# A change to a kernel

A Trainium2 kernel in raw Bass. Each change is traced through the code before it is run; then its result is given, and at the end why.

## The inputs

From the reference program:

~~~python
kernel_name = 'mk_adaln_attn_ffn_d1_seqx_r4_448bc6'
~~~

The reference program's inputs, by name, type and shape:

~~~text
x: float32 [32, 64, 1024]
itok_B_3_7: int32 [32]
itok_B_6_15: int32 [32]
L0_cond_weight: float32 [8, 1024, 1024]
L0_attn_w_qkv: float32 [3072, 1024]
L0_attn_q_ln_w: float32 [1024]
L0_attn_q_ln_b: float32 [1024]
L0_attn_k_ln_w: float32 [1024]
L0_attn_k_ln_b: float32 [1024]
L0_attn_w_out: float32 [1024, 1024]
L0_cond2_base_weight: float32 [1024, 1024]
L0_cond2_base_bias: float32 [1024]
L0_cond2_lora_A_w: float32 [32, 16, 1024]
L0_cond2_lora_B_w: float32 [32, 1024, 16]
L0_ffn_W: float32 [1024, 1024]
L0_ffn_b: float32 [1024]
L0_ffn_A: float32 [64, 1024]
L0_ffn_B: float32 [1024, 64]
L0_ffn_gate_w: float32 [4, 1024]
L0_ffn_gate_b: float32 [4]
~~~

## The kernel

This version passes the check below. Parts that the changes do not touch are left out, as marked.

~~~python
from contextlib import ExitStack
from functools import partial
import numpy as np
import concourse.bass as bass
from concourse import mybir
ALU = mybir.AluOpType
ACT = mybir.ActivationFunctionType
AX_X = mybir.AxisListType.X
F32 = mybir.dt.float32
F32R = mybir.dt.float32r
I32 = mybir.dt.int32
P = 128
# ... lines 13 to 15 left out
QUARTERS = 4
RAW_SLOTS = 6
Q, K, V, O, G, F = range(6)
def adaln_attention_ffn(nc, x, ids_expert, ids_lora, w_cond, w_qkv, q_w, q_b, k_w, k_b, w_out,
                        w_base, b_base, lora_a, lora_b, w_ffn, b_ffn, ffn_a, ffn_b, gate_w, gate_b, out):
    B, S, D = x.shape
    E = w_cond.shape[0]
    KC = D // P
    NT = B * S // P
    PAIRS = NT // 2
    HEADS = 32
    DH = D // HEADS
    QO = D // QUARTERS
    OB = QO // P
    HC = KC // 2
    SQ = 32
    NB = P // SQ
    PASSES = 2 * QUARTERS
    STEPS = PASSES * NT
    PACK = 8
    RANK = lora_a.shape[1]
    N_LORA = lora_a.shape[0]
    MAXR = ffn_a.shape[0]
    NG = gate_w.shape[0]
    AG = MAXR + NG
    R2 = 2 * RANK
    FCH = (D + AG) // 3
# ... lines 43 to 49 left out
    assert OB == 2 and E * OB == NT and KC == 2 * HC
# ... lines 51 to 55 left out
    wc_rows = w_cond.rearrange("e (q ob p) (h i) -> q h e ob p i", q=QUARTERS, p=P, h=2)
    wq_rows = w_qkv[0:D, :].rearrange("(o p) (h i) -> o h p i", p=P, h=2)
    x_halves = x.rearrange("b s d -> (b s) d").rearrange("(t p) (h i) -> t h p i", p=P, h=2)
    w_rows = {Q: w_qkv[0:D, :], K: w_qkv[D:2 * D, :], V: w_qkv[2 * D:3 * D, :], O: w_out, G: w_ffn}
    base_cols = w_base.rearrange("(k p) (i n) -> i p k n", p=P, n=P)
    lora_b_rows = lora_b.rearrange("n (o p) r -> n p o r", p=P)
    ffn_b_rows = ffn_b.rearrange("(o p) r -> p o r", p=P)
# ... lines 63 to 69 stand in the diff
    b_d = nc.dram_tensor("b_d", (FW,), F32).ap()
    act_src = {Q: cT_d, K: cT_d, V: cT_d, O: tr_d[V], F: tr_d[O]}
    with ExitStack() as ctx:
        def sb(name, shape, dt=F32, scope=ctx):
            return scope.enter_context(nc.sbuf_tensor(name, shape, dt))
        def sem(name):
            return ctx.enter_context(nc.semaphore(name))
        def sem2(name):
            return [sem(f"{name}{u}") for u in range(2)]
        ident = sb("ident", [P, P])
        ids_sb = sb("ids_sb", [1, 2 * B], I32)
        ids_pack = sb("ids_pack", [1, B // PACK], I32)
        ln_cols = sb("ln_cols", [P, 4, KC * NB])
# ... lines 83 to 88 left out
        cond = ExitStack()
        wc = [sb(f"wc{h}", [P, E, HC, 2, QO], F32R, cond) for h in range(2)]
        x_st = sb("x_st", [P, 3, HC, 2, 2, S], F32R, cond)
        over_w = sb("over_w", [P, 2 * KC * (D + FX) + HEADS * S - 4 * E * HC * QO - 3 * HC * 2 * P], F32, cond)
        x_in = sb("x_in", [P, 3, HC, P], F32, cond)
        over_act = sb("over_act", [P, 5 * D - 3 * HC * P], F32, cond)
        x_tr = sb("x_tr", [P, 3, HC, P], F32, cond)
# ... lines 96 to 102 stand in the diff
        w0_hi = sb("w0_hi", [P, KC, D], F32R, early)
        w0_lo = sb("w0_lo", [P, KC, D], F32R, early)
        alibi = sb("alibi", [P, HEADS, S], F32, early)
# ... lines 106 to 118 left out
        w_hi = {Q: w0_hi, K: w1_hi, V: w0_hi, O: w1_hi, G: wg_hi, F: w1_hi}
        w_lo = {Q: w0_lo, K: w1_lo, V: w0_lo, O: w1_lo, G: wg_lo, F: w1_lo}
        act_raw = sb("act_raw", [P, 2, KC, P])
# ... lines 122 to 156 left out
        wps = [bank("wps0"), bank("wps1")]
        xps = [bank(f"xps{n}") for n in range(4)]
        acc3 = [acc[0], acc[1], wps[0]]
        ids_packed = sem("ids_packed")
        ids_in, ident_ready, cols_in, cols_scaled, consts_ready = (
            sem(n) for n in ("ids_in", "ident_ready", "cols_in", "cols_scaled", "consts_ready"))
        x_loaded, xT_stored, xT_loaded = ([sem(f"{n}{r}") for r in range(3)] for n in ("x_loaded", "xT_stored", "xT_loaded"))
        x_turned = sem("x_turned")
# ... lines 165 to 173 stand in the diff
        acc_done = [sem2(f"acc_done{c}_") for c in range(3)]
        acc_free = [sem(f"acc_free{c}") for c in range(3)]
        stats_step, var_ready, std_ready, ln_scaled = (sem(n) for n in ("stats_step", "var_ready", "std_ready", "ln_scaled"))
        nat_ready, turned, tr_ready, tr_stored = (sem2(n) for n in ("nat_ready", "turned", "tr_ready", "tr_stored"))
        q_loaded, k_loaded, scores_done, scores_biased, max_ready, shifted, exp_ready, sum_ready, rsum_ready, probs_ready, pT_done = (
            sem(n) for n in ("q_loaded", "k_loaded", "scores_done", "scores_biased", "max_ready", "shifted",
                             "exp_ready", "sum_ready", "rsum_ready", "probs_ready", "pT_done"))
        pT_ready, pT_used = sem2("pT_ready"), sem2("pT_used")
        alibi_step, v_spread = sem("alibi_step"), sem("v_spread")
        res_loaded, out_stored = (sem2(n) for n in ("res_loaded", "out_stored"))
        mask_ready, bb_in, wb_loaded, bias_cleared, bias_add_in, bias_step, bias_col_ready, bias_stored, bias_row_in = (
            sem(n) for n in ("mask_ready", "bb_in", "wb_loaded", "bias_cleared", "bias_add_in", "bias_step",
                             "bias_col_ready", "bias_stored", "bias_row_in"))
        la_loaded, gl_loaded, fb_loaded = sem2("la_loaded"), sem2("gl_loaded"), sem2("fb_loaded")
        ident_r_ready, comb_hi, g_stored = (sem(n) for n in ("ident_r_ready", "comb_hi", "g_stored"))
        la_ready = sem("la_ready")
        u_done, u_masked, u_step, u_split, uT_done, u_ready = (
            sem(n) for n in ("u_done", "u_masked", "u_step", "u_split", "uT_done", "u_ready"))
        la_hi_ready, la_lo_ready = sem("la_hi_ready"), sem("la_lo_ready")
# ... lines 193 to 201 stand in the diff
                eng.sem_inc(counter, 1)
        def over_steps(main, tail):
            for i in range(STEPS):
                main(i)
                if i >= 2 and place(i - 2)[1]:
                    tail(i - 2)
        def place(i):
            n, t = divmod(i, NT)
            return n // 2, n % 2, t, t % 2
        def c_tiles(i):
            q, _, t, _ = place(i)
            return PAIRS * q + t // 2
        def wc_blocks(i):
            n, t = divmod(i, NT)
            if t >= NT - 2:
                return ()
# ... lines 218 to 224 stand in the diff
                o, h = divmod(b, 2)
                return tuple(w[:, HC * h:HC * (h + 1), o * P:(o + 1) * P] for w in (w0_hi, w0_lo))
            e, ob = divmod(b, OB)
            return tuple(wc[n % 2][:, e, :, a, ob * P:(ob + 1) * P] for a in range(2))
        def over_phases(eng, before, main, prep, tail, mid):
            for p in (Q, K, V, O):
# ... lines 231 to 240 left out
                if p != O:
# ... lines 242 to 260 left out
        def over_last(eng, main, tail):
# ... lines 262 to 267 left out
            with eng.Fori(0, PAIRS - 2) as j:
                pair(j)
            pair(PAIRS - 2)
            main(NT - 1, PAIRS - 1, 1)
            tail(NT - 2, PAIRS - 1, 0)
            tail(NT - 1, PAIRS - 1, 1)
        def uses(p, i):
            return PAIRS * min(p, G) + (GT // 2 if p == F else 0) + i
        def tiles_before(p):
            return NT * min(p, G) + (GT if p == F else 0)
# ... lines 278 to 284 stand in the diff
            return slice(0, R2 + FCH) if c == 0 else slice(R2 + c * FCH, R2 + (c + 1) * FCH)
        def last_part(c, first=0, end=FCH):
            off = R2 if c == 0 else 0
            return acc3[c][:, off + first:off + end]
        def nothing(*_):
# ... lines 290 to 294 left out
        def _(sp):
# ... lines 296 to 298 left out
            def load_columns(n):
                with nc.allow_non_contiguous_dma(reason="layer norm weights by square"):
                    for a in range(NB):
                        sp.dma_start(ln_cols[a * SQ:(a + 1) * SQ, n, :],
                                     (q_w, q_b, k_w, k_b)[n].rearrange("(m j) -> j m", j=SQ)).then_inc(cols_in, 16)
            def load_squares(dst, rows, loaded):
                for b, part in enumerate(rows):
                    sp.dma_start(dst[b * SQ:(b + 1) * SQ, :].rearrange("i (k a j) -> i k a j", k=KC, a=NB), part).then_inc(loaded, 16)
            def load_block(g):
# ... lines 308 to 312 left out
                rows = wq_rows[b // 2, b % 2, :, :] if n == PASSES else wc_rows[n // 2, n % 2, b // OB, b % OB, :, :]
                sp.dma_start(wc_raw[:, g % RAW_SLOTS, :, :].rearrange("p k n -> p (k n)"), rows).then_inc(wc_loaded[g % RAW_SLOTS], 16)
            def load_x(i):
                if i >= 3:
                    sp.wait_ge(x_turned, i - 2)
                _, h, t, _ = place(i)
                sp.dma_start(x_in[:, i % 3, :, :].rearrange("p k n -> p (k n)"), x_halves[t, h, :, :]).then_inc(x_loaded[i % 3], 16)
            def store_xT(i):
                _, h, t, u = place(i)
                sp.wait_ge(x_copied[u], i // 2 + 1)
                sp.dma_start(xT_d[t, :, HC * h:HC * (h + 1), :], x_tr[:, i % 3, :, :]).then_inc(xT_stored[i % 3], 16)
            def load_xT(i):
# ... lines 325 to 337 stand in the diff
                if i + 4 < 2 * NT:
                    load_x(i + 4)
                if i + 2 < 2 * NT:
                    store_xT(i + 2)
                if 2 * NT <= i + 5 < STEPS:
                    load_xT(i + 5)
                for g in wc_blocks(i):
                    load_block(g + RAW_SLOTS)
                if 0 <= i - 3 * NT < 4:
                    load_columns(i - 3 * NT)
                if i == STEPS - NT:
                    load_w(K, 0)
                if i == STEPS - 8:
                    for w in range(2):
                        load_act(Q, w, 0, w)
            def load_w(p, b):
                if not (p == K and isinstance(b, int) and b == 0):
# ... lines 355 to 358 left out
                elif p == O:
                    for g in range(4):
                        src = w_out.rearrange("n (c g d) -> n g c d", g=4, d=DH)[bass.ds(b * P, P), g, :, :]
                        sp.dma_start(w_raw[:, g * KC * DH:(g + 1) * KC * DH].rearrange("p (c d) -> p c d", d=DH), src).then_inc(w_loaded, 16)
                else:
                    squares = w_rows[p][bass.ds(b * P, P), :].rearrange("(a i) (k b j) -> b i k a j", i=SQ, k=KC, j=SQ)
                    load_squares(w_raw[:, :], [squares[n, :, :, :, :] for n in range(NB)], w_loaded)
            def load_act(p, t, i, u):
                sp.wait_ge(act_lo_ready[u], uses(p, i))
                if p == Q and isinstance(t, int) and t < 2:
                    sp.wait_ge(x_turned, 2 * NT)
                    sp.wait_ge(cT_stored[u], 16 * (PAIRS * (QUARTERS - 1) + 1) + 1)
                if p == O:
                    sp.wait_ge(tr_stored[u], 16 * (uses(V, i) + 1) + 1)
                if p == F:
                    sp.wait_ge(tr_stored[u], 16 * (uses(O, i) + 1) + 1)
                if p == G:
                    if t in COLUMN_TILES:
                        sp.dma_start(act_raw[:, u, :, :], base_cols[COLUMN_TILES[t], :, :, :]).then_inc(act_loaded[u], 16)
                        return
                    for n in range(P // RANK):
                        adapter = sp.value_load(ids_sb[0:1, bass.ds(B + P // RANK * ADAPTER_TILES[t] + n, 1)], min_val=0, max_val=N_LORA - 1)
# ... lines 381 to 388 stand in the diff
            def turned_tile(src, t):
                squares = src[bass.ds(t, 1), :, :].rearrange("o (a j) (k b i) -> b j (o k) a i", j=SQ, k=KC, i=SQ)
                return [squares[n, :, :, :, :] for n in range(NB)]
            def load_lora_a(t):
                adapters = [sp.value_load(ids_sb[0:1, bass.ds(B + 2 * t + s, 1)], min_val=0, max_val=N_LORA - 1) for s in range(2)]
                if isinstance(t, int) and t == 0:
                    for w in range(2):
                        sp.wait_ge(tr_stored[w], 16 * uses(O, PAIRS) + 1)
                else:
                    sp.wait_ge(la_ready, t)
                for s, n in enumerate(adapters):
                    squares = lora_a[bass.ds(n, 1), :, :].rearrange("a r (k b j) -> b (a r) k j", b=NB, j=SQ)
                    for b in range(NB):
                        sp.dma_start(la_sq[b * SQ + s * RANK:b * SQ + (s + 1) * RANK, :, :], squares[b, :, :, :]).then_inc(la_loaded[s], 16)
# ... lines 403 to 426 left out
            def spread_bias():
                sp.wait_ge(bias_stored, 32)
                for w in range(2):
                    sp.wait_ge(tr_stored[w], 16 * uses(O, PAIRS) + 1)
# ... lines 431 to 497 left out
            def tail(p, t, i, u):
                sp.wait_ge(tr_ready[u], uses(p, i) + 2)
                dst = (tr_d[p][bass.ds(t, 1), :, :, :].rearrange("a p k n -> p (a k n)") if p == V
                       else tr_d[p][bass.ds(t, 1), :, :].rearrange("a p d -> p (a d)"))
                sp.dma_start(dst, tr_sb[:, 1 if p == V else u, :, :].rearrange("p k n -> p (k n)")).then_inc(tr_stored[u], 16)
            def tail_last(t, i, u):
                sp.wait_ge(acc_free[2], GT + t + 2)
# ... lines 505 to 518 left out
            for u in range(2):
                sp.wait_ge(cT_stored[u], 16 * QUARTERS * PAIRS + 1)
            over_phases(sp, nothing, main, prep, tail, nothing)
            over_combine(sp, main_combine, tail)
            over_last(sp, main_last, tail_last)
            for u in range(2):
                sp.wait_ge(out_stored[u], 16 * PAIRS + 1)
                sp.wait_ge(tr_stored[u], 16 * PAIRS * 4 + 1)
# ... lines 527 to 529 left out
        def _(pe):
            start(pe, from_one_pe)
            pe.wait_ge(ident_ready, 2)
            def turn_x(i):
# ... lines 534 to 559 stand in the diff
                if s == 0 and i >= 2:
                    pe.wait_ge(c_summed, 2 * i - 2)
                for k in range(HC):
                    for a in range(2):
                        last = nc.tensor.matmul(acc[u][:, s * QO:(s + 1) * QO], x_st[:, i % 3, k, s, :, :].rearrange("p a n -> p (a n)"),
                                                wc[h][:, bass.ds(e, 1), k, a, :].rearrange("p e n -> p (e n)"),
                                                start=(k == 0 and a == 0), stop=(k == HC - 1 and a == 1))
                if s:
                    last.then_inc(cpair_done, 1)
            def step(i):
                nonlocal packed
                if i + 2 < 2 * NT:
                    turn_x(i + 2)
                if 2 * i % PACK == 0:
                    pe.reg_mov(word, packs[2 * i % B // PACK])
                    packed = pe.snap(word, min_val=0, max_val=E ** PACK - 1)
# ... lines 576 to 582 stand in the diff
                    if s < len(late):
                        turn_block(late[s])
            packed = None
            word = pe.alloc_register("word")
            for g in range(NT):
                turn_block(g)
                if g in (NT // 2, NT // 2 + 2):
                    turn_x((g - NT // 2) // 2)
# ... lines 591 to 597 stand in the diff
                rows = AG if isinstance(b, int) and b == KC else P
                extra = 16 if rows == AG else 0
                pe.wait_ge(w_loaded, 16 * loads(p, b) + extra)
                raw = w_raw[0:rows, :]
                for h in range(2):
                    pe.wait_ge(w_lo_ready[h], blocks(p, b))
                    for k in range(4):
                        last = nc.tensor.transpose(wps[h][:, k * P:k * P + rows],
                                                   raw[:, (4 * h + k) * P:(4 * h + k + 1) * P], ident[0:rows, 0:rows])
                    last.then_inc(w_turned[h], 1)
            def turn_u(t, step):
                if step == 6:
                    pe.wait_ge(u_split, t + 1)
                    nc.tensor.transpose(wps[1][:, P:2 * P], u_parts[:, :, :].rearrange("p a r -> p (a r)"), ident[:, :]).then_inc(uT_done, 1)
            def turn_gated(t, step):
                if step == 10:
                    pe.wait_ge(a_ready, 2 * t + 2)
                    nc.tensor.transpose(wps[1][:, 0:P], a_parts[:, :, :].rearrange("p a r -> p (a r)"), ident[:, :]).then_inc(aT_done, 1)
# ... lines 616 to 620 left out
            def turn_ffn_b():
                for w in range(2):
                    pe.wait_ge(fb_loaded[w], 16)
                    pe.wait_ge(tr_ready[w], uses(O, PAIRS) + 1)
                for r in range(2):
                    for o in range(4):
                        last = nc.tensor.transpose(xps[2 + r][:, o * P:(o + 1) * P], ffn_b_nat[:, 4 * r + o, :], ident[:, :])
                last.then_inc(fb_turned, 1)
            def scores_all(t, i, u):
                pe.wait_ge(q_loaded, 16 * NB * (t + 1))
                pe.wait_ge(k_loaded, 16 * NB * (t + 1))
                if isinstance(t, int) and t == 0:
                    for w in range(2):
                        pe.wait_ge(tr_ready[w], uses(V, 0) + 1)
                else:
                    pe.wait_ge(scores_biased, 4 * t + 1)
                    for w in range(2):
                        pe.wait_ge(pT_ready[w], 2 * t + 1)
                for half in range(2):
                    if half and not (isinstance(t, int) and t == 0):
                        pe.wait_ge(tr_ready[1 - u], uses(V, i + u) + 1)
                    for c in range(KC):
                        for g in (2 * half, 2 * half + 1):
                            rows = slice(DH * g, DH * g + DH)
                            for s in range(2):
                                last = nc.tensor.matmul(xps[g][s * S:(s + 1) * S, c * S:(c + 1) * S],
                                                        q_in[rows, c, s * S:(s + 1) * S], k_in[rows, c, s * S:(s + 1) * S],
                                                        start=True, stop=True)
                            if c == KC - 1:
                                last.then_inc(scores_done, 1)
            def turn_probs(t, g):
                pe.wait_ge(probs_ready, 4 * t + g + 1)
                pe.wait_ge(pT_ready[g % 2], 2 * t + g // 2 + 1)
                for n in range(4):
                    h = 8 * g + 2 * n
                    last = nc.tensor.transpose(xps[g % 2][:, n * P:(n + 1) * P],
                                               scores[:, h:h + 2, :].rearrange("p h k -> p (h k)"), ident[:, :])
                last.then_inc(pT_done, 1)
# ... lines 659 to 662 left out
            def products(p, u, c, dst, cols, close, between=nothing):
                done = 0
                for k in range(KC):
                    for n, (a, w) in enumerate(((act_hi, w_hi[p]), (act_hi, w_lo[p]), (act_lo, w_hi[p]))):
                        last = nc.tensor.matmul(dst, a[:, u, k, :], w[:, k, cols], start=(k == 0 and n == 0),
# ... lines 668 to 671 left out
                return last
            def main(p, t, i, u):
# ... lines 674 to 676 left out
                if p == V and not (isinstance(t, int) and t == 0):
                    late = (t - 1, i + u - 1, 1 - u)
                if p == O and isinstance(t, int) and t == 0:
                    late = (NT - 1, PAIRS - 1, 1)
                if late:
# ... lines 682 to 690 stand in the diff
                pe.wait_ge(act_hi_ready[u], uses(G, i) + 1)
                pe.wait_ge(act_lo_ready[u], uses(G, i) + 1)
                if t == 0:
                    pe.wait_ge(ident_r_ready, 1)
                n = COLUMN_TILES.get(t, 0)
                for c in range(3):
                    pe.wait_ge(acc_free[c], (NT * G if c < 2 else 0) + t + 1)
                    first, end = (max(c * FCH, min((c + 1) * FCH, AG + m * P)) for m in (n, n + 1))
                    plain = t not in COLUMN_TILES or first == end
                    last = products(G, u, c, acc3[c][:, 0:FCH], slice(c * FCH, (c + 1) * FCH), True)
                    if not plain:
                        last = nc.tensor.matmul(acc3[c][:, first - c * FCH:end - c * FCH], ident_r[:, :],
                                                ident_r[:, first - AG - n * P:end - AG - n * P],
                                                start=False, stop=True, skip_group_check=True)
                    last.then_inc(acc_done[c][u], 1)
                    if t == GT - 1 and c == 1:
                        turn_ffn_b()
            def main_last(t, i, u):
                pe.wait_ge(act_hi_ready[u], uses(F, i) + 1)
                pe.wait_ge(act_lo_ready[u], uses(F, i) + 1)
# ... lines 711 to 714 left out
                for c in range(3):
                    pe.wait_ge(acc_free[c], (tiles_before(F) if c < 2 else GT) + t + 1)
                    cols = last_cols(c)
                    between = partial((nothing, turn_u, turn_gated)[c], t)
                    last = products(F, u, c, acc3[c][:, 0:cols.stop - cols.start], cols, True, between)
                    if c == 0:
                        last.then_inc(u_done, 1)
# ... lines 722 to 730 left out
                for c in range(3):
                    first = AG if c == 0 else 0
                    for n, w in enumerate((fb_hi, fb_lo)):
                        last = nc.tensor.matmul(last_part(c, first), aT_st[:, :], w[:, 0, c * FCH + first - AG:(c + 1) * FCH - AG],
                                                start=False, stop=(n == 1), skip_group_check=True)
                    last.then_inc(acc_done[c][u], 1)
# ... lines 737 to 739 left out
            def tail(p, t, i, u):
                if p == V:
                    pe.wait_ge(v_spread, t + 1)
                    pe.wait_ge(tr_ready[1 - u], uses(V, i + u) + 1)
                    def weigh_v(g):
                        pe.wait_ge(pT_ready[g % 2], 2 * t + g // 2 + 2)
                        for s in range(2):
                            for n in range(4):
                                hp = 4 * g + n
                                col = hp // 2 % 4 * P + s * S
                                last = nc.tensor.matmul(xps[2 + hp // 8][S * (hp % 2):S * (hp % 2) + S, col:col + S],
                                                        v_bd[:, s, hp, :], pT_sb[:, g % 2, n, s * S:(s + 1) * S], start=True, stop=True)
                        last.then_inc(pT_used[g % 2] if g < 3 else turned[u], 1)
# ... lines 753 to 756 left out
            over_phases(pe, before, main, prep, tail, nothing)
            before(G)
            over_combine(pe, main_combine, tail)
            over_last(pe, main_last, nothing)
        @block.scalar
# ... lines 762 to 772 stand in the diff
                if n >= 2 and b == 0:
                    act.wait_ge(cpair_done, NT * (n - 1))
                nc.scalar.activation(wc_place(g)[0], wc_bank(g)[:, :].rearrange("p (k n) -> p k n", k=HC), ACT.Copy).then_inc(wc_hi_ready, 1)
            def x_hi(i):
                u = i % 2
                if i < 2 * NT:
                    act.wait_ge(x_turned, i + 1)
                    src = xps[2 + u][:, :].rearrange("p (k s n) -> p k s n", s=2, n=S)
                else:
                    act.wait_ge(xT_loaded[i % 3], 16 * len(range(2 * NT + (i - 2 * NT) % 3, i + 1, 3)))
                    src = x_tr[:, i % 3, :, :].rearrange("p k (s n) -> p k s n", s=2)
                if i >= 3:
                    act.wait_ge(cpair_done, i - 2)
                nc.scalar.activation(x_st[:, i % 3, :, :, 0, :], src, ACT.Copy).then_inc(xs_hi_ready, 1)
                if i < 2 * NT and u == 0:
                    if i >= 3:
                        act.wait_ge(xT_stored[i % 3], 16 * (i // 3))
                    nc.scalar.activation(x_tr[:, i % 3, :, :].rearrange("p k n -> p (k n)"), xps[2][:, :], ACT.Copy).then_inc(x_copied[0], 1)
            def low_half(i):
                u = i % 2
                act.wait_ge(cpair_done, i + 1)
                if i >= 1:
                    act.wait_ge(c_summed, 2 * i)
                nc.scalar.activation(c_low[:, :], acc[u][S:P, :], ACT.Copy).then_inc(c_low_ready, 1)
            def step(i):
                if i + 2 < STEPS:
                    x_hi(i + 2)
                late = wc_blocks(i)
                for g in late[:1]:
                    block_hi(g)
                low_half(i)
                for g in late[1:]:
                    block_hi(g)
                if i == STEPS - 3:
                    split_act(Q, 0, 0, 0)
            def split_w(p, b):
# ... lines 809 to 813 left out
                for h in range(2):
                    act.wait_ge(w_turned[h], blocks(p, b) + 1)
                    cols = slice(0, AG) if last_block else bass.ds(off + b * P, P)
                    nc.scalar.activation(w_hi[p][:, 4 * h:4 * h + 4, cols],
                                         wps[h][:, :].rearrange("p (k n) -> p k n", k=4)[:, :, 0:n], ACT.Copy).then_inc(w_hi_ready[h], 1)
# ... lines 819 to 884 left out
            def before_last():
                act.wait_ge(fb_turned, 1)
                for r in range(2):
                    nc.scalar.activation(fb_hi[:, 0, r * 512:(r + 1) * 512], xps[2 + r][:, :], ACT.Copy).then_inc(fb_hi_ready, 1)
            def main_last(t, i, u):
# ... lines 890 to 897 left out
                act.wait_ge(acc_free[2], GT + t + 1)
                nc.scalar.activation(aT_st[:, :], wps[1][:, 0:P], ACT.Copy).then_inc(aT_ready, 1)
            def prep(p, b):
                split_w(p + 1, b)
            def tail(p, t, i, u):
# ... lines 903 to 906 left out
                act.wait_ge(turned[u], uses(p, i) + 2)
                act.wait_ge(tr_stored[1 - u], 16 * uses(p, i + u) + 1)
                for h in range(2):
                    last = nc.scalar.activation(tr_sb[:, 1, 4 * h:4 * h + 4, :].rearrange("p k n -> p (k n)"), xps[2 + h][:, :], ACT.Copy)
                last.then_inc(tr_ready[u], 1)
            def mid(p, t, i, u):
# ... lines 913 to 916 left out
                else:
                    act.wait_ge(turned[1 - u], uses(V, i + u) + 1)
                for c in range(2):
                    act.wait_ge(acc_free[c], NT * V + t + 2)
                heads = v_nat[:, :].rearrange("p (a two g d) -> p g a two d", two=2, g=4, d=DH)
                for s in range(2):
                    pairs = v_bd[:, s, :, :].rearrange("p (g m) d -> p g m d", g=4)
                    for two in range(2):
                        last = nc.scalar.activation(pairs[two * S:(two + 1) * S, :, :, two * DH:(two + 1) * DH],
                                                    heads[s * S:(s + 1) * S, :, :, two, :], ACT.Copy)
                last.then_inc(v_spread, 1)
            nc.scalar.activation(std_rstd[:, 0:1], eps_col[:, 0:1], ACT.Copy)
            for g in range(NT):
# ... lines 930 to 938 stand in the diff
            over_last(act, main_last, nothing)
        @block.vector
        def _(dve):
            start(dve, from_one_dve)
# ... lines 943 to 948 left out
            def block_lo(g):
                dve.wait_ge(wc_hi_ready, g + 1)
                hi, lo = wc_place(g)
# ... lines 952 to 957 stand in the diff
                        dve.wait_ge(x_copied[0], i // 2 + 1)
# ... lines 959 to 965 stand in the diff
                    nc.vector.tensor_copy(x_tr[:, i % 3, :, :].rearrange("p k n -> p (k n)"), xps[3][:, :]).then_inc(x_copied[1], 1)
            def add_halves(i, s):
                q, h, t, u = place(i)
                dve.wait_ge(c_low_ready, i + 1)
                if h:
                    dve.wait_ge(c_turned[u], c_tiles(i) + 1)
                    dst = c_sum[s * S:(s + 1) * S, u, :]
                else:
                    if q:
# ... lines 975 to 980 stand in the diff
            def step(i):
                if i + 2 < STEPS:
                    x_lo(i + 2)
# ... lines 984 to 989 stand in the diff
                    block_lo(g)
                if i == STEPS - 2:
                    first_act_lo()
            for g in range(NT):
                block_lo(g)
                if g in (NT // 2, NT // 2 + 2):
                    x_lo((g - NT // 2) // 2)
            over_steps(step, nothing)
# ... lines 998 to 1004 stand in the diff
                for h in range(2):
                    dve.wait_ge(w_hi_ready[h], blocks(p, b) + 1)
                    cols = slice(0, AG) if last_block else bass.ds(off + b * P, P)
                    nc.vector.tensor_tensor(w_lo[p][:, 4 * h:4 * h + 4, cols],
                                            wps[h][:, :].rearrange("p (k n) -> p k n", k=4)[:, :, 0:n],
                                            w_hi[p][:, 4 * h:4 * h + 4, cols].bitcast(F32), ALU.subtract).then_inc(w_lo_ready[h], 1)
            def clip_v(t, i, u, c):
                if not (isinstance(t, int) and t == 0):
                    dve.wait_ge(v_spread, t)
                else:
                    dve.wait_ge(tr_stored[0], 16 * uses(V, 0) + 1)
                dve.wait_ge(acc_done[c][u], uses(V, i) + 1)
                nc.vector.tensor_scalar(v_nat[:, c * 512:(c + 1) * 512], acc[c][:, :], CLIP, -CLIP, ALU.min, ALU.max).then_inc(acc_free[c], 1)
            def bias_max(t, g):
                n, part = 4 * t + g, scores[:, 8 * g:8 * g + 8, :]
                dve.wait_ge(scores_done, n + 1)
                nc.vector.tensor_tensor(part, xps[g][:, :].rearrange("p (h k) -> p h k", k=S), alibi[:, 8 * g:8 * g + 8, :], ALU.add).then_inc(scores_biased, 1)
                dve.wait_ge(scores_biased, n + 2)
# ... lines 1023 to 1031 left out
            def softmax(t, clip):
                if isinstance(t, int) and t == 0:
                    dve.wait_ge(alibi_step, HEADS + 5)
                    for w in range(2):
                        dve.wait_ge(tr_ready[w], uses(V, 0) + 1)
                        dve.wait_ge(turned[w], uses(V, 0) + 1)
# ... lines 1038 to 1047 left out
            def turn_out(p, i, u):
                dve.wait_ge(tr_stored[u], 16 * uses(p, i) + 1)
                nc.vector.transpose(tr_sb[:, u, :, :].rearrange("p k n -> p (k n)"), nat[:, u, :]).then_inc(turned[u], 1)
                if p == O:
                    dve.wait_ge(turned[u], uses(p, i) + 2)
                    dve.sem_inc(tr_ready[u], 1)
            def turn_w(p, b):
                dve.wait_ge(w_loaded, 16 * loads(p, b))
                for h in range(2):
                    dve.wait_ge(w_lo_ready[h], blocks(p, b))
                    nc.vector.transpose(wps[h][:, :], w_raw[:, h * 512:(h + 1) * 512]).then_inc(w_turned[h], 1)
            def main(p, t, i, u):
                if p in (Q, K) and u == 1 and not (isinstance(t, int) and t == NT - 1):
                    turn_w(p + 1, i + 1)
                if p in (Q, K):
                    n = NT * p + t
                    dve.wait_ge(turned[u], uses(p, i) + 1)
# ... lines 1065 to 1073 stand in the diff
                        dve.wait_ge(acc_free[c], n + 2)
                        nc.vector.bn_stats(bn_st[:, c, :], nat[:, u, c * 512:(c + 1) * 512]).then_inc(stats_step, 1)
                    dve.wait_ge(stats_step, 3 * n + 2)
# ... lines 1077 to 1082 left out
                    nc.vector.tensor_scalar(nat[:, u, :], nat[:, u, :], mean_var[:, 0:1], std_rstd[:, 1:2],
                                            ALU.subtract, ALU.mult).then_inc(nat_ready[u], 1)
# ... lines 1085 to 1087 left out
                    for n, op in enumerate((ALU.mult, ALU.add)):
                        dve.wait_ge(turned[u] if n == 0 else ln_scaled, (uses(p, i) + 2) if n == 0 else NT * p + t + 1)
                        col = ln_cols[:, 2 * p + n, :].unsqueeze(2).to_broadcast([P, KC * NB, SQ])
                        nc.vector.tensor_tensor(squares, squares, col, op).then_inc(tr_ready[u] if n else ln_scaled, 1)
# ... lines 1092 to 1099 left out
                if p == O and isinstance(t, int) and t == NT - 1:
                    for w in range(2):
                        dve.wait_ge(turned[w], uses(V, PAIRS) + 1)
                    nc.vector.tensor_copy(ident_r[:, :], ident[:, :]).then_inc(ident_r_ready, 1)
                if p == O:
                    dve.wait_ge(turned[u], uses(p, i) + 1)
                    if isinstance(t, int) and t == 0:
                        dve.wait_ge(turned[1], uses(O, 0) + 1)
                    dve.wait_ge(res_loaded[u], 16 * i + 16)
                    for c in range(2):
                        dve.wait_ge(acc_done[c][u], uses(p, i) + 1)
                        part = (slice(None), u, slice(c * 512, (c + 1) * 512))
                        nc.vector.tensor_tensor(nat[part], acc[c][:, :], aux[part], ALU.add).then_inc(acc_free[c], 1)
                    if isinstance(t, int) and t == 0:
                        dve.wait_ge(v_spread, NT)
                    for c in range(2):
                        dve.wait_ge(acc_free[c], NT * O + t + 2)
# ... lines 1117 to 1175 left out
            def main_last(t, i, u):
# ... lines 1177 to 1183 left out
                for c in range(3):
                    dve.wait_ge(acc_done[c][u], (uses(F, 0) if c < 2 else GT // 2) + i + 1)
                    first = AG if c == 0 else 0
                    nc.vector.tensor_tensor(nat[:, u, c * FCH + first - AG:(c + 1) * FCH - AG], last_part(c, first),
                                            bias_row[:, c * FCH + first:(c + 1) * FCH], ALU.add).then_inc(acc_free[c], 1)
            def gates(t):
# ... lines 1190 to 1195 left out
                nc.vector.tensor_scalar(gate[:, 1, :], ag[:, MAXR:AG], gate[:, 0, 0:1], None, ALU.subtract).then_inc(gate_step, 1)
# ... lines 1197 to 1211 left out
                nc.vector.tensor_tensor(a_parts[:, 1, :].bitcast(F32R), a_msk[:, :], a_parts[:, 0, :], ALU.subtract).then_inc(a_ready, 1)
# ... lines 1213 to 1216 left out
            over_phases(dve, nothing, main, prep, nothing, nothing)
            over_combine(dve, main_combine, nothing)
            dve.wait_ge(mask_ready, 3)
            before_last()
            over_last(dve, main_last, nothing)
        @block.gpsimd
        def _(pool):
            nc.gpsimd.memset(ident[:, :], 0.0).then_inc(ident_ready, 1)
            nc.gpsimd.memset(eps_col[:, :], LN_EPS).then_inc(consts_ready, 1)
            pool.wait_ge(ident_ready, 1)
            nc.gpsimd.affine_select(out=ident[:, :], in_=ident[:, :], compare_op=ALU.not_equal, fill=1.0, base=0,
                                    pattern=[[-1, P]], channel_multiplier=1).then_inc(ident_ready, 1)
            def add_parts(i):
                q, h, t, u = place(i)
                if not h:
# ... lines 1232 to 1238 stand in the diff
            def build_alibi(part):
                if part == 0:
                    nc.gpsimd.memset(v_bd[:, :, :, :], 0.0).then_inc(alibi_step, 1)
# ... lines 1242 to 1257 left out
            def shift(t):
                for g in range(4):
                    part = scores[:, 8 * g:8 * g + 8, :]
                    pool.wait_ge(max_ready, 4 * t + g + 1)
                    nc.gpsimd.tensor_tensor(part, part, smax[:, 8 * g:8 * g + 8].unsqueeze(2).to_broadcast([P, 8, S]), ALU.subtract).then_inc(shifted, 1)
            def main(p, t, i, u):
# ... lines 1264 to 1273 left out
                if p == K and isinstance(t, int) and t in (0, NT - 3):
                    pool.wait_ge(act_lo_ready[1 - u], uses(K, i + u) + 1)
                    build_alibi({0: 3, NT - 3: 4}[t])
            def main_combine(t, i, u):
                if t + 1 < GT:
                    split_act(G, i + u, 1 - u)
                else:
                    split_act(F, 0, 0)
                if t == 0:
                    for w in range(2):
                        pool.wait_ge(tr_ready[w], uses(V, 0) + 1)
                    nc.gpsimd.memset(u_mask, 0.0).then_inc(mask_ready, 1)
                    pool.wait_ge(mask_ready, 1)
                    for n in range(2):
                        nc.gpsimd.memset(u_mask[n * S:(n + 1) * S, n * RANK:(n + 1) * RANK], 1.0).then_inc(mask_ready, 1)
                    pool.wait_ge(mask_ready, 3)
# ... lines 1290 to 1296 stand in the diff
_INS = ["x", "itok_B_3_7", "itok_B_6_15", "L0_cond_weight", "L0_attn_w_qkv", "L0_attn_q_ln_w", "L0_attn_q_ln_b",
        "L0_attn_k_ln_w", "L0_attn_k_ln_b", "L0_attn_w_out", "L0_cond2_base_weight", "L0_cond2_base_bias",
        "L0_cond2_lora_A_w", "L0_cond2_lora_B_w", "L0_ffn_W", "L0_ffn_b", "L0_ffn_A", "L0_ffn_B",
# ... lines 1300 to 1315 left out
~~~

## The check

Each version is built for the chip and then run in the instruction-level simulator with its race detector on. The run must end, and the outputs must be finite and agree with the reference within bounds. A version can fail by a data race, a semaphore race, a deadlock, NaN or inf, wrong values, a read of memory that it has not written, or a refusal by the build. The simulator fills memory that was never written with NaN and refuses most reads of bytes that still belong to an earlier tile. The race detector takes semaphore waits and drains, with what follows from them, as order. Queue order serves between TensorE's matmuls and transposes, except in the row-tile case below; on another engine it does not order a compute instruction's write after an earlier compute instruction's read, whatever the distance. It also counts as data races, when nothing orders them, two engines on one PSUM bank and 32-partition quadrant, reads included; two matmuls from different row tiles of one tiling mode into one bank and quadrant; and two Pool instructions in which different Q7 cores both read or both write the same 16 partitions, the cores being counted from each operand's start partition. A wait on an engine's compute instruction covers its earlier compute instructions. Most reads of SBUF or PSUM bytes last written under another tensor's name are refused, padding included.

## Change 1, to the kernel above

~~~diff
--- before.py
+++ after.py
@@ -63,7 +63,7 @@
     def dram(name, chunked):
         return nc.dram_tensor(name, (NT, P, KC, P) if chunked else (NT, P, D), F32).ap()
     xT_d = dram("xT_d", True)
-    cT_d = dram("cT_d", True)
+    cT_d = dram("cT_d", False)
     tr_d = {Q: dram("qT_d", False), K: dram("kT_d", False), V: dram("attT_d", True),
             O: dram("x1T_d", False)}
     g_d = nc.dram_tensor("g_d", (NT, R2, 2, FW), F32).ap()
@@ -96,7 +96,7 @@
         c_part = sb("c_part", [P, NT, QO], F32, cond)
         wc_raw = sb("wc_raw", [P, RAW_SLOTS, HC, P], F32, cond)
         c_sum = sb("c_sum", [P, 2, QO], F32, cond)
-        cT_sb = sb("cT_sb", [P, 2, OB, P], F32, cond)
+        cT_sb = sb("cT_sb", [P, 2, QO], F32, cond)
         c_low = sb("c_low", [S, 2 * QO], F32, cond)
         cond.close()
         early = ExitStack()
@@ -165,9 +165,9 @@
         x_copied = sem2("x_copied")
         wc_loaded = [sem(f"wc_loaded{r}") for r in range(RAW_SLOTS)]
         wc_turned, wc_hi_ready, wc_lo_ready = (sem(n) for n in ("wc_turned", "wc_hi_ready", "wc_lo_ready"))
-        xs_hi_ready, xs_lo_ready, cpair_done, c_low_ready, c_summed = (
-            sem(n) for n in ("xs_hi_ready", "xs_lo_ready", "cpair_done", "c_low_ready", "c_summed"))
-        c_ready, c_turned, cT_ready, cT_stored = (sem2(n) for n in ("c_ready", "c_turned", "cT_ready", "cT_stored"))
+        xs_hi_ready, cpair_done, c_low_ready, c_summed = (
+            sem(n) for n in ("xs_hi_ready", "cpair_done", "c_low_ready", "c_summed"))
+        xs_lo_ready, c_ready, c_turned, cT_stored = (sem2(n) for n in ("xs_lo_ready", "c_ready", "c_turned", "cT_stored"))
         w_loaded = sem("w_loaded")
         w_turned, w_hi_ready, w_lo_ready = (sem2(n) for n in ("w_turned", "w_hi_ready", "w_lo_ready"))
         act_loaded, act_hi_ready, act_lo_ready = (sem2(n) for n in ("act_loaded", "act_hi_ready", "act_lo_ready"))
@@ -193,9 +193,9 @@
         fb_turned, fb_hi_ready, fb_lo_ready = (sem(n) for n in ("fb_turned", "fb_hi_ready", "fb_lo_ready"))
         ag_done, ag_ready, gate_step, gate_exp, a_ready, aT_done, aT_ready = (
             sem(n) for n in ("ag_done", "ag_ready", "gate_step", "gate_exp", "a_ready", "aT_done", "aT_ready"))
-        from_one_pe = [*turned, *c_turned, *pT_used]
-        from_one_act = [*cT_ready, *tr_ready, *pT_ready]
-        from_one_dve = [*acc_free, scores_biased]
+        from_one_pe = [*turned, *pT_used]
+        from_one_act = [*tr_ready, *pT_ready]
+        from_one_dve = [*acc_free, *c_turned, scores_biased]
         from_one_sp = [*cT_stored, *tr_stored, *out_stored]
         def start(eng, counters):
             for counter in counters:
@@ -218,7 +218,7 @@
             first = NT * (n + 1) + (2 * t if t < 2 else t + 2)
             return (first, first + 1) if t < 2 else (first,)
         def wc_bank(g):
-            return (xps[0], xps[1], wps[1])[g % 3]
+            return (xps[0], xps[1], wps[1], wps[0])[g % 4]
         def wc_place(g):
             n, b = divmod(g, NT)
             if n == PASSES:
@@ -278,7 +278,8 @@
         def acts_in(p, i, u):
             last = GT if p == F else 2 * i + u if p == G else -1
             adapters = sum(t % 2 == u and t <= last for t in ADAPTER_TILES)
-            return 16 * (uses(p, i) + 1 + (P // RANK - 1) * adapters + ((NB - 1) * (i + 1) if p == F else 0))
+            return 16 * (uses(p, i) + 1 + (P // RANK - 1) * adapters + (NB - 1) * (PAIRS * 3 if p >= O else uses(p, i) + 1)
+                     + ((NB - 1) * (i + 1) if p == F else 0))
         def blocks(p, b):
             return KC * (p - 1) + b
         def last_cols(c):
@@ -325,13 +326,13 @@
                 if i < 2 * NT + 3:
                     for r in range(3):
                         sp.wait_ge(xT_stored[r], 16 * ((i - 1 - r) // 3 if i - 3 < 2 * NT else 0))
-                sp.wait_ge(xs_lo_ready, i - 2)
+                sp.wait_ge(xs_lo_ready[1 - i % 2], (i - 3) // 2 + 1)
                 _, h, t, _ = place(i)
                 sp.dma_start(x_tr[:, i % 3, :, :], xT_d[t, :, HC * h:HC * (h + 1), :]).then_inc(xT_loaded[i % 3], 16)
             def store_c(i):
                 q, _, t, u = place(i)
-                sp.wait_ge(cT_ready[u], c_tiles(i) + 2)
-                sp.dma_start(cT_d[t, :, OB * q:OB * q + OB, :], cT_sb[:, u, :, :]).then_inc(cT_stored[u], 16)
+                sp.wait_ge(c_turned[u], c_tiles(i) + 2)
+                sp.dma_start(cT_d[t, :, QO * q:QO * (q + 1)], cT_sb[:, u, :]).then_inc(cT_stored[u], 16)
             def step(i):
                 if i >= 3 and place(i - 3)[1]:
                     store_c(i - 3)
@@ -381,8 +382,8 @@
                         sp.dma_start(act_raw[:, u, :, n * RANK:(n + 1) * RANK],
                                      lora_b_rows[bass.ds(adapter, 1), :, :, :].rearrange("a p o r -> p (a o) r")).then_inc(act_loaded[u], 16)
                     return
-                if p == F:
-                    load_squares(act_raw[:, u, :, :].rearrange("p k n -> p (k n)"), turned_tile(tr_d[O], t), act_loaded[u])
+                if p in (Q, K, V, F):
+                    load_squares(act_raw[:, u, :, :].rearrange("p k n -> p (k n)"), turned_tile(act_src[p], t), act_loaded[u])
                     return
                 sp.dma_start(act_raw[:, u, :, :].rearrange("p k n -> p (k n)"),
                              act_src[p][bass.ds(t, 1), :, :, :].rearrange("a p k n -> p (a k n)")).then_inc(act_loaded[u], 16)
@@ -534,26 +535,18 @@
                 u = i % 2
                 pe.wait_ge(x_loaded[i % 3], 16 * (i // 3 + 1))
                 if i >= 2:
-                    pe.wait_ge(xs_lo_ready, i - 1)
+                    pe.wait_ge(xs_lo_ready[u], i // 2)
                     pe.wait_ge(x_copied[u], i // 2)
                 for k in range(HC):
                     last = nc.tensor.transpose(xps[2 + u][:, k * P:(k + 1) * P], x_in[:, i % 3, k, :], ident[:, :])
                 last.then_inc(x_turned, 1)
             def turn_block(g):
                 pe.wait_ge(wc_loaded[g % RAW_SLOTS], 16 * (g // RAW_SLOTS + 1))
-                if g >= 3:
-                    pe.wait_ge(wc_lo_ready, g - 2)
+                if g >= 4:
+                    pe.wait_ge(wc_lo_ready, g - 3)
                 for k in range(HC):
                     last = nc.tensor.transpose(wc_bank(g)[:, k * P:(k + 1) * P], wc_raw[:, g % RAW_SLOTS, k, :], ident[:, :])
                 last.then_inc(wc_turned, 1)
-            def turn_c(i):
-                u = i % 2
-                pe.wait_ge(c_ready[u], c_tiles(i) + 1)
-                pe.wait_ge(cT_ready[u], c_tiles(i) + 1)
-                pe.wait_ge(cT_ready[1 - u], c_tiles(i) + u + 1)
-                for ob in range(OB):
-                    last = nc.tensor.transpose(wps[0][:, u * QO + ob * P:u * QO + (ob + 1) * P], c_sum[:, u, ob * P:(ob + 1) * P], ident[:, :])
-                last.then_inc(c_turned[u], 1)
             def expert_products(i, s, packed):
                 _, h, t, u = place(i)
                 e = packed // E ** ((2 * t + s) % PACK) % E
@@ -576,7 +569,7 @@
                 if i % NT == 0:
                     pe.wait_ge(wc_lo_ready, i + NT)
                 pe.wait_ge(xs_hi_ready, i + 1)
-                pe.wait_ge(xs_lo_ready, i + 1)
+                pe.wait_ge(xs_lo_ready[i % 2], i // 2 + 1)
                 late = wc_blocks(i)
                 for s in range(2):
                     expert_products(i, s, packed)
@@ -591,7 +584,7 @@
                 if g == NT // 2:
                     pe.wait_ge(ids_packed, PACK)
                     packs = [pe.value_load(ids_pack[0:1, n:n + 1], min_val=0, max_val=E ** PACK - 1) for n in range(B // PACK)]
-            over_steps(step, turn_c)
+            over_steps(step, nothing)
             pe.wait_ge(wc_lo_ready, NT * (PASSES + 1))
             pe.wait_ge(c_summed, 2 * STEPS)
             def turn_w(p, b):
@@ -682,9 +675,6 @@
                     scores_all(*late)
                 for c in range(2):
                     pe.wait_ge(acc_free[c], NT * p + t + 1)
-                    if p == Q and isinstance(t, int) and t == 0 and c == 1:
-                        turn_c(STEPS - 2)
-                        turn_c(STEPS - 1)
                     between = partial(turn_early, late[0]) if late and c else nothing
                     products(p, u, c, acc[c][:, :], slice(c * 512, (c + 1) * 512), True, between).then_inc(acc_done[c][u], 1)
             def main_combine(t, i, u):
@@ -762,11 +752,6 @@
         def _(act):
             start(act, from_one_act)
             act.wait_ge(consts_ready, 1)
-            def copy_c(i):
-                u = i % 2
-                act.wait_ge(c_turned[u], c_tiles(i) + 2)
-                act.wait_ge(cT_stored[u], 16 * c_tiles(i) + 1)
-                nc.scalar.activation(cT_sb[:, u, :, :].rearrange("p o n -> p (o n)"), wps[0][:, u * QO:(u + 1) * QO], ACT.Copy).then_inc(cT_ready[u], 1)
             def block_hi(g):
                 n, b = divmod(g, NT)
                 act.wait_ge(wc_turned, g + 1)
@@ -930,9 +915,7 @@
                 block_hi(g)
                 if g in (NT // 2, NT // 2 + 2):
                     x_hi((g - NT // 2) // 2)
-            over_steps(step, copy_c)
-            for i in range(STEPS - 2, STEPS):
-                copy_c(i)
+            over_steps(step, nothing)
             over_phases(act, nothing, main, prep, tail, mid)
             over_combine(act, main_combine, tail)
             before_last()
@@ -952,6 +935,8 @@
                 nc.vector.tensor_tensor(lo, wc_bank(g)[:, :].rearrange("p (k n) -> p k n", k=HC), hi.bitcast(F32), ALU.subtract).then_inc(wc_lo_ready, 1)
             def x_lo(i):
                 u = i % 2
+                if i >= 2 * NT and u:
+                    return
                 dve.wait_ge(xs_hi_ready, i + 1)
                 if i < 2 * NT:
                     if u == 0:
@@ -959,7 +944,7 @@
                     src = xps[2 + u][:, :].rearrange("p (k s n) -> p k s n", s=2, n=S)
                 else:
                     src = x_tr[:, i % 3, :, :].rearrange("p k (s n) -> p k s n", s=2)
-                nc.vector.tensor_tensor(x_st[:, i % 3, :, :, 1, :], src, x_st[:, i % 3, :, :, 0, :].bitcast(F32), ALU.subtract).then_inc(xs_lo_ready, 1)
+                nc.vector.tensor_tensor(x_st[:, i % 3, :, :, 1, :], src, x_st[:, i % 3, :, :, 0, :].bitcast(F32), ALU.subtract).then_inc(xs_lo_ready[u], 1)
                 if i < 2 * NT and u == 1:
                     if i >= 3:
                         dve.wait_ge(xT_stored[i % 3], 16 * (i // 3))
@@ -975,6 +960,11 @@
                         dve.wait_ge(c_ready[u], c_tiles(i) - PAIRS + 1)
                     dst = c_part[s * S:(s + 1) * S, t, :]
                 nc.vector.tensor_tensor(dst, acc[u][0:S, s * QO:(s + 1) * QO], c_low[:, s * QO:(s + 1) * QO], ALU.add).then_inc(c_summed, 1)
+            def turn_c(i):
+                u = i % 2
+                dve.wait_ge(c_ready[u], c_tiles(i) + 1)
+                dve.wait_ge(cT_stored[u], 16 * c_tiles(i) + 1)
+                nc.vector.transpose(cT_sb[:, u, :], c_sum[:, u, :]).then_inc(c_turned[u], 1)
             def first_act_lo():
                 dve.wait_ge(act_hi_ready[0], 1)
                 nc.vector.tensor_tensor(act_lo[:, 0, :, :], act_raw[:, 0, :, :], act_hi[:, 0, :, :].bitcast(F32), ALU.subtract).then_inc(act_lo_ready[0], 1)
@@ -984,6 +974,8 @@
                 late = wc_blocks(i)
                 for g in late[:1]:
                     block_lo(g)
+                if i >= 2 and place(i - 2)[1]:
+                    turn_c(i - 2)
                 for s in range(2):
                     add_halves(i, s)
                 for g in late[1:]:
@@ -998,7 +990,7 @@
             dve.wait_ge(cols_in, 64 * NB)
             nc.vector.tensor_scalar(ln_cols[:, 0:2, :], ln_cols[:, 0:2, :], SCALE, None, ALU.mult).then_inc(cols_scaled, 1)
             for w in range(2):
-                dve.wait_ge(c_ready[w], QUARTERS * PAIRS)
+                turn_c(STEPS - 2 + w)
             def split_w(p, b):
                 last_block = isinstance(b, int) and b == KC
                 n, off = (AG, 0) if last_block else (P, AG if p == G else 0)
@@ -1065,9 +1057,6 @@
                     for c in range(2):
                         dve.wait_ge(acc_done[c][u], uses(p, i) + 1)
                         nc.vector.tensor_scalar(nat[:, u, c * 512:(c + 1) * 512], acc[c][:, :], CLIP, -CLIP, ALU.min, ALU.max).then_inc(acc_free[c], 1)
-                    if p == Q and isinstance(t, int) and t == 0:
-                        for w in range(2):
-                            dve.wait_ge(cT_ready[w], QUARTERS * PAIRS + 1)
                     if isinstance(t, int) and t == 0:
                         turn_w(p + 1, 0)
                     for c in range(2):
@@ -1232,7 +1221,17 @@
                     return
                 pool.wait_ge(c_summed, 2 * i + 2)
                 nc.gpsimd.tensor_tensor(c_sum[:, u, :], c_sum[:, u, :], c_part[:, t, :], ALU.add).then_inc(c_ready[u], 1)
-            over_steps(add_parts, nothing)
+            def x_lo(i):
+                pool.wait_ge(xs_hi_ready, i + 1)
+                if i == 2 * NT + 1:
+                    pool.wait_ge(xs_lo_ready[1], NT)
+                src = x_tr[:, i % 3, :, :].rearrange("p k (s n) -> p k s n", s=2)
+                nc.gpsimd.tensor_tensor(x_st[:, i % 3, :, :, 1, :], src, x_st[:, i % 3, :, :, 0, :].bitcast(F32), ALU.subtract).then_inc(xs_lo_ready[1], 1)
+            def step(i):
+                if 2 * NT <= i + 2 < STEPS and i % 2:
+                    x_lo(i + 2)
+                add_parts(i)
+            over_steps(step, nothing)
             def split_act(p, i, u):
                 pool.wait_ge(act_hi_ready[u], uses(p, i) + 1)
                 nc.gpsimd.tensor_tensor(act_lo[:, u, :, :], act_raw[:, u, :, :], act_hi[:, u, :, :].bitcast(F32), ALU.subtract).then_inc(act_lo_ready[u], 1)
@@ -1290,7 +1289,8 @@
             def main_last(t, i, u):
                 if not (isinstance(t, int) and t == NT - 1):
                     split_act(F, i + u, 1 - u)
-            pool.wait_ge(xs_lo_ready, STEPS)
+            for w in range(2):
+                pool.wait_ge(xs_lo_ready[w], STEPS // 2)
             over_phases(pool, nothing, main, nothing, nothing, nothing)
             over_combine(pool, main_combine, nothing)
             over_last(pool, main_last, nothing)
~~~

### Trace

1. Hunks in order.
- `cT_d` becomes unchunked; `cT_sb` becomes `[P, 2, QO]`.
- `xs_lo_ready` splits by parity, `cT_ready` goes, and `c_turned` moves from `from_one_pe` to `from_one_dve`.
- `wc_bank` gains `wps[0]` (`g % 4`).
- `acts_in` gains a term.
- `load_xT` and `store_c` wait on other counters; Q, K and V load through `load_squares`.
- PE: `turn_x`, `turn_block` and `step` waits change; `turn_c` and its two late calls go.
- ACT: `copy_c` goes.
- DVE: `x_lo` skips odd late steps, `turn_c` is added, and the `cT_ready` wait before `turn_w` goes.
- Pool: `x_lo` for odd late steps, and two final waits.

2. Shapes. `OB == 2` and `QUARTERS = 4` give QO 256, D 1024, KC 8, HC 4. With E = 8 as a sample, NT is 16, PAIRS 8 and STEPS 128. `cT_sb` had 2·2·128 = 512 floats and has 2·256 = 512, so later addresses do not move. Semaphores drop by one.

3. Does the block transpose give the layout that the load undoes? The Trainium skill's Vector engine page says the VectorE transpose works on independent 32×32 blocks. So `nc.vector.transpose(cT_sb[:, u, :], c_sum[:, u, :])` puts token 32a+i, feature 32m+j at partition 32a+j, column 32m+i. `store_c` places it at column 256q+32m+i, so the feature square is 8q+m. `turned_tile` reads `"o (a j) (k b i) -> b j (o k) a i"` and `load_squares` writes rows 32b+j, columns (k a i). That is feature 128k+32b+j at token 32a+i, as the operand needs. All 128 rows and 1024 columns are written.

4. Counts for four DMAs. First Q: 16·(0+1+3·1) = 64, four DMAs of 16. K, i=2: uses 10, 16·(11+33) = 704 = 64·11. O, i=0: 16·(25 + 3·24) = 1552 = 64·24 + 16. F keeps the 24-load term and adds 3(i+1). The counts agree.

5. Parity counters. Even steps and odd steps below 2NT belong to DVE, odd steps from 2NT to Pool. Pool's first is i+2 = 33 at its step 31; its last is 127 at step 125. `xs_lo_ready[1]` receives 16 from DVE and 48 from Pool, 64 = STEPS//2. Can a Pool increment meet a wait meant for DVE's? `if i == 2 * NT + 1: pool.wait_ge(xs_lo_ready[1], NT)` makes all 16 DVE increments precede it.
- `turn_x(i)` wants `x_lo(i-2)`: (i-2)//2+1 = i//2.
- `load_xT(35)` wants `x_lo(32)`: index 0, 32//2+1 = 17, the 17th increment.
- PE step 127 wants index 1 at 64.

6. Pool's `x_lo` operands. They are SBUF only: `x_tr` and `x_st`, all from partition 0, so cores keep their own 16 partitions. The output's k and s steps are 256 and 128, which fold into one dimension. Could it overwrite an `x_st` slot still in use? `x_hi(i)` waits `cpair_done >= i-2`, step i-3 finished, and Pool waits `xs_hi_ready >= i+1`. That chain also carries the `xT_loaded` wait, so the read of `x_tr` is ordered after its DMA. The next load of the slot waits for this `x_lo`.

7. DVE `turn_c`. At step i it turns i-2 before `add_halves(i)`. For i=18 (t=2, h=1), `turn_c(16)` waits `c_ready[0] >= 1` and `cT_stored[0] >= 1`, met by the initial increment, and raises `c_turned[0]` from 1 to 2. `add_halves(18)` waits c_tiles+1 = 2. This wait gives the same-engine read of `c_sum` its order before the write. `store_c(16)` waits 2. At the end, `turn_c(126)` and `turn_c(127)` want `c_ready` at 24+7+1 = 32, the value the removed wait had; 32 turns plus one make 33, the last store's demand. Overwriting `cT_sb` waits for all prior stores of that u.

8. Cycle check. DVE step i's `turn_c(i-2)` needs Pool's `add_parts(i-2)`, possibly behind Pool's `x_lo(i)`. That needs ACT `x_hi(i)` at ACT step i-2, thus PE step i-3 and `load_xT(i)` at SP step i-5. SP step i-5 first stores c of i-8, turned at DVE step i-6. The store of i-4, which `turn_c(i-2)` needs, is at SP step i-1 and wants DVE step i-2. Each dependency goes to an earlier step. SP's `load_act(Q, ...)` at step 120 wants tiles 0 and 1 of the last quarter, stored at SP steps 115 and 116. No loop closes.

9. Four banks. Block g writes `wc_bank(g)` after `wc_lo_ready >= g-3`, blocks 0 to g-4 finished; block 4 waits 1. ACT waits `wc_turned`, and DVE waits `wc_hi_ready`. `wps[0]` had only the removed `turn_c` and `copy_c` in this stage.

10. The removed `cT_ready` wait stood before DVE's `turn_w(p + 1, 0)`, which writes `wps[0]` and `wps[1]`. Does the queue leave DVE's own `block_lo` reads unordered? PE waits `wc_lo_ready >= NT * (PASSES + 1)`, covering every block, before the products, and DVE waits `acc_done` for both c before `turn_w`. The wait on PE carries it.

11. Reused SBUF. By the declared sizes, the act tensors start at `x_in`, and the second half of `act_lo` appears to reach `x_tr`; their declarations are partly left out. Pool's final waits cover both parities at 64 before it writes `act_lo`. A DVE write over `c_part` or `x_tr` follows `c_ready` at 32 (Pool's last `x_lo` is earlier on Pool) and `acc_done`, whose PE waited `xs_lo_ready`. `c_sum` is now last read on DVE; the clip's `acc_free` and the wait `acc_free[c], n + 2` cover it for later DVE writes. SP still waits all `cT_stored` before the phases. Which tensors lie over `cT_sb` is left out; the last store now comes earlier than before.

12. Other removed ACT and PE waits guarded only `wps[0]`, `c_sum` and `cT_sb`, settled in steps 7, 9 and 10.

13. No fault remains from the printed lines. The riskiest new access is Pool's write of `x_st[:, i % 3, :, :, 1, :]` sharing `xs_lo_ready[1]` with DVE; `pool.wait_ge(xs_lo_ready[1], NT)` and the `xs_hi_ready` wait close it. The forecast is a pass, with some doubt for the unseen memory layout.

Verdict before the run: it passes the check (chance of passing: 80 in 100).

### Result

The version passed the check. It also gave the right result on a Trainium2 chip.

## Why change 1 passed

A near version deadlocked:

~~~text
DeadlockException: Deadlock detected!
simulate(): machine quiescent with 19 timeline(s) still parked — deadlock:
  core 0 I-226: parked on SemWait { wait: SyncWait { sync_type: semaphore, id: 135, ant_name: Some("c_turned0"), wait_mode: sem_ge_imm, wait_value: Some(2), wait_reg: None }, receive_overhead_ns: 0 }
  core 0 I-23397: parked on SemWait { wait: SyncWait { sync_type: semaphore, id: 130, ant_name: Some("c_summed"), wait_mode: sem_ge_imm, wait_value: Some(38), wait_reg: None }, receive_overhead_ns: 8 }
[cut]
~~~

From that version to this one:

~~~diff
--- before.py
+++ after.py
@@ -975,4 +975,6 @@
                 for g in late[:1]:
                     block_lo(g)
+                if i >= 2 and place(i - 2)[1]:
+                    turn_c(i - 2)
                 for s in range(2):
                     add_halves(i, s)
@@ -985,5 +987,5 @@
                 if g in (NT // 2, NT // 2 + 2):
                     x_lo((g - NT // 2) // 2)
-            over_steps(step, turn_c)
+            over_steps(step, nothing)
             dve.wait_ge(cols_in, 64 * NB)
             nc.vector.tensor_scalar(ln_cols[:, 0:2, :], ln_cols[:, 0:2, :], SCALE, None, ALU.mult).then_inc(cols_scaled, 1)
~~~

The easiest place to break was the order inside the DVE queue. The old `turn_c` ran on PE as the tail of `over_steps`, while DVE's `add_halves` waited for it with `dve.wait_ge(c_turned[u], c_tiles(i) + 1)`. The change makes DVE both the producer and the waiter, so the turn must be issued first.

At step 18 (NT = 16, h = 1, t = 2, u = 0), `add_halves` wants `c_turned[0]` at 2. The initial increment gives 1, and `turn_c(16)` gives the second. `over_steps` calls `main(i)` before `tail(i - 2)`.

In the near version `turn_c(16)` therefore stood behind the wait it had to satisfy. The message shows a wait for that value: `c_turned0` at 2. It names no engine, and SP's `store_c(16)` wants the same value, so the line may be either; both need `turn_c(16)`. The wait for `c_summed` at 38 follows, because 18 finished steps give 36. It is likely Pool's `add_parts(18)`, but ACT's `low_half(19)` and PE's step 20 want the same value.

In this version `if i >= 2 and place(i - 2)[1]:` calls `turn_c(i - 2)` before the `add_halves` loop. The two last tiles are turned after the loop. The deciding rule comes from the code: a queue blocked at a wait cannot reach its own later increment. The message confirms it.

The trace in hindsight. The forecast was right. Step 7 decided it: it ran step 18, put `turn_c(16)` ahead of `add_halves(18)` and found `c_turned[0]` going from 1 to 2, the very wait on which the near version stuck. One phrase there is false as written: "waits `c_ready[0] >= 1` and `cT_stored[0] >= 1`, met by the initial increment". Only `cT_stored` stands in a `from_one` list; `c_ready[0]` reaches 1 through Pool's `add_parts(16)`. Step 13 called another access riskiest, though the near run broke at step 7's place. Step 11 rested on declarations partly left out; the pass settles that doubt for the simulator, and the right result on trn2 for the chip run made.

To carry over. When a producer moves onto the engine that waits for its semaphore, check with real step numbers that it is issued before that wait, above all where a loop helper runs its tail after the main body.
